# A change to a kernel

A Trainium2 kernel in raw Bass. Each change is traced through the code before it is run; then its result is given, and at the end why.

## The inputs

The reference program's inputs, by name, type and shape:

~~~text
L0_attn_hidden_states: float32 [4, 512, 512]
L0_attn_Wq: float32 [512, 2048]
L0_attn_Wk: float32 [512, 2048]
L0_attn_Wv: float32 [512, 2048]
L0_attn_Wo: float32 [2048, 512]
L0_attn_bo: float32 [512]
L0_ffn_gate_w: float32 [8, 512]
L0_ffn_gate_proj_w: float32 [8, 256, 512]
L0_ffn_up_proj_w: float32 [8, 256, 512]
L0_ffn_down_proj_w: float32 [8, 512, 256]
L0_c: float32 [4, 512]
L0_wmod: float32 [512, 3072]
L1_attn_W_in: float32 [1024, 512]
L1_attn_W_out: float32 [512, 1024]
L1_attn_A_theta: float32 [2, 512, 16]
L1_attn_B_real: float32 [2, 512, 16]
L1_attn_B_imag: float32 [2, 512, 16]
L1_attn_C_real: float32 [2, 512, 16]
L1_attn_C_imag: float32 [2, 512, 16]
L1_attn_norm_w: float32 [512]
L1_ffn_w_gate: float32 [512, 2048]
L1_ffn_w_up: float32 [512, 2048]
L1_ffn_w_down: float32 [2048, 512]
L1_c: float32 [4, 512]
L1_wmod: float32 [512, 3072]
~~~

## The kernel

This version passes the check below. Parts that the changes do not touch are left out, as marked.

~~~python
import math
from contextlib import ExitStack
import concourse.bass as bass
from concourse import mybir
F32 = mybir.dt.float32
F32R = mybir.dt.float32r
BF16 = mybir.dt.bfloat16
I32 = mybir.dt.int32
U32 = mybir.dt.uint32
ALU = mybir.AluOpType
ACT = mybir.ActivationFunctionType
AX_X = mybir.AxisListType.X
P = 128
NB = 4
S = 512
H = 512
NT = S // P
NC = H // P
GA = 8
GE = 8
# ... lines 21 to 28 left out
R_GA0, R_GB0, R_G1, R_R1, R_GB1, R_SB0, R_CB0 = range(7)
N_ROWS = 7
# ... lines 31 to 38 left out
STATS = [(2, 0), (2, 1), (2, 2), (2, 3), ("y", 0), (3, 0), ("y", 1), (3, 1), ("y", 2), (3, 2), ("y", 3), (3, 3)]
# ... lines 40 to 44 left out
MT = P
SLOTS = (2 * NB * S + GE * (MT - 1)) // MT
HS_ROWS = GE * CAP + NB * S
ZERO_ROWS = HS_ROWS // (4 * (GA - 2))
# ... lines 49 to 51 left out
NY = 4
NS = 8
SPARE = NY * P
# ... lines 55 to 121 left out
RING = plan_ring()
# ... lines 123 to 131 left out
    tail = tail_of(stage, g, b)
# ... lines 133 to 157 left out
def build(nc, x_in, wa, wbe, wdn, winout, coef, cT, wmod0, wmod1, gwT, bo, norm_w, out, rows_d_):
    rows_d = nc.dram_tensor("mod_rows_d", (N_ROWS, NB, H), F32, kind="Internal").ap()
    hs_d = nc.dram_tensor("hs_d", (HS_ROWS, HP), F32, kind="Internal").ap()
    u_d = nc.dram_tensor("u_d", (SPARE + NB * S, H), F32, kind="Internal").ap()
    ws_d = nc.dram_tensor("ws_d", (GE, 2, 6, P, 512), F32, kind="Internal").ap()
    with ExitStack() as ctx:
        def sb(name, shape, dt=F32):
            return ctx.enter_context(nc.sbuf_tensor(name, shape, dt))
        def sem(name):
            return ctx.enter_context(nc.semaphore(name))
# ... lines 168 to 170 left out
        row = sb("row", [P, 2, H])
        xnb = sb("xnb", [P, NT * HP])
        xn = xnb[:, 0:NT * H].rearrange("p (t n) -> p t n", t=NT)
        ident = sb("ident", [P, P])
        modc = sb("modc", [P, 4, 2, NC, NB])
        scT = sb("scT", [P, 2, NC, NB])
        cTs = sb("cTs", [P, 2, NC, NB])
        kcoef = sb("kcoef", [P, 8])
        gcol = sb("gcol", [P, NC, NB])
        st6 = sb("st6", [P, NT, 6])
        mv = sb("mv", [P, NT, 2])
        ve = sb("ve", [P, NT])
        tiny = sb("tiny", [P, 1])
        na = sb("na", [P, NT])
# ... lines 185 to 191 stand in the diff
        gwr = sb("gwr", [P, NC, 8])
        m4 = sb("m4", [P, 2, NT])
        mark = sb("mark", [1, len(MOD_PARTS)])
        def shared(makers):
            outs = []
            for maker in makers:
                with ExitStack() as part:
                    outs.append(maker(lambda name, shape, dt=F32: part.enter_context(
                        nc.sbuf_tensor(name, shape, dt))))
            return outs
        def over_hT(a):
            return (a("hg", [P, 3, HP]), a("hts", [P, 2, 2, NC, MT], F32R), a("sgs", [P, 2, 256]),
                    a("pps", [P, 2, 256]), a("at", [P, 2, 2, 2, MT], F32R),
                    a("mst", [P, 8, 1024]), a("tab", [1, 5, TABW], I32), a("sm", [P, NS, 4]))
        (hT, hF, (hg, hts, sgs, pps, at, mst, tab, sm)) = shared(
            [lambda a: a("hT", [P, 2, NC, NB * S], F32R), lambda a: a("hF", [P, NC, NB * S]), over_hT])
        hold1 = sb("hold1", [P, 16384])
        def weights(a):
# ... lines 210 to 215 stand in the diff
            return a("before_x0", [P, 4096]), a("x0", [P, 2, NT, H])
        def over_h1(a):
# ... lines 218 to 225 stand in the diff
        def over_a(a):
            return (a("kt", [P, 2, 2, 256], F32R), a("vt", [P, 2, 2, 2, VW], F32R), a("qt", [P, 2, 2, S], F32R),
                    a("ot", [P, 2, 2, S], F32R), a("kvb", [P, 2, 2, P], F32R), a("rr", [P, 2, S]),
                    a("bor", [P, H]), a("colrow", [NB, H]), a("kvs", [P, 2, VW]))
        def over_ot(a):
            return a("before_num", [P, 5136]), a("num", [P, 2, S])
# ... lines 232 to 245 stand in the diff
        wq = W1b[:, 0:2048].rearrange("p (s c n) -> p s c n", s=2, c=NC)
        wo = W1b[:, 2048:4096].rearrange("p (s c n) -> p s c n", s=2, c=2)
        esp = W2[:, :].rearrange("p (x s n) -> p x s n", x=2, s=2)
# ... lines 249 to 254 stand in the diff
        def scratch(at_, *shape):
            size = math.prod(shape)
            v = stage[:, 1, at_:at_ + size]
# ... lines 258 to 262 left out
        pmask, base, desc = scratch(0, NT + 1, 8), scratch(40, 8), scratch(48, 8)
# ... lines 264 to 285 left out
        bank = [ctx.enter_context(nc.psum_tensor(f"bank{i}", [P, 512], F32)) for i in range(8)]
# ... lines 287 to 309 left out
        row_stored = [sem(f"mod_row_stored{i}") for i in range(N_ROWS)]
# ... lines 311 to 320 left out
        ring_read = sem("ring_read")
        ring_done = sem("ring_done")
# ... lines 323 to 367 left out
        at_lo = sem("b_act_lo")
        dn_full = sem("b_down_full")
        y_evac = sem("b_slot_out_weighted")
# ... lines 371 to 377 stand in the diff
        m_loaded = sem("m_loaded")
        m_scaled = sem("m_scaled")
        m_full = sem("m_full")
# ... lines 381 to 403 left out
        def _(sp):
            sp.dma_start(cTs[:, :, :, :], cT).then_inc(c_loaded, 16)
            def mod_load(i):
                if i > 0:
                    sp.wait_ge(ring_full, RING[("mod", i - 1, "row")] + 1)
                layer, part = MOD_PARTS[i]
                sp.dma_start(mw[:, :], (wmod0, wmod1)[layer][part]).then_inc(mw_loaded, 16)
# ... lines 411 to 414 left out
            def wa_slice(g, j):
                raw(split_a_at(g, j), stage[:, j % 2, :],
                    wa[bass.ds(g, 1), :, j, :].rearrange("a p n -> p (a n)")).then_inc(stage_full[j % 2], 16)
            def we_slice(g, j):
                if j < 3:
                    dst = stage[:, j % 2, :]
                    src = wbe[bass.ds(g - 1, 1), :, j * 1024:(j + 1) * 1024].rearrange("a p n -> p (a n)")
                else:
                    dst = stage[:, 1, :].rearrange("p (e n) -> p e n", e=2)
                    src = wbe[GE - 2:GE, :, bass.ds((g - 1) * 512, 512)].rearrange("e p n -> p e n")
                raw(split_e_at(g, j), dst, src).then_inc(stage_full[j % 2], 16)
            def we_store(g, j):
                x = j % 2
                sp.wait_ge(split_done, split_e_at(g, j) + 1)
                for half in (HI, LO):
# ... lines 430 to 433 left out
                    else:
                        sp.dma_start(ws_d[GE - 2:GE, half, bass.ds(g - 1, 1), :, :].rearrange("e a p n -> p (e a) n"),
                                     esp[:, x, half, :].rearrange("p (e n) -> p e n", e=2).bitcast(F32)) \
                            .then_inc(e_stored[x], 16)
            def zero_rows(g, b):
                sp.wait_ge(zero_ready, 1)
                dst = hs_d[bass.ds(((g - 1) * NB + b) * ZERO_ROWS, ZERO_ROWS), :]
                sp.dma_start(dst.rearrange("(p r) n -> p (r n)", p=P).rearrange("p (k m) -> p k m", k=8),
                             bor[:, 0:ZW].unsqueeze(1).to_broadcast([P, 8, ZW])).then_inc(zero_done, 16)
            def load_x_again(b):
                if b < 2:
                    sp.wait_ge(e_stored[0], 64 * (GA - 2))
                    sp.wait_ge(e_stored[1], 64 * (GA - 2))
                else:
# ... lines 448 to 460 stand in the diff
                    sp.wait_ge(ring_done, RING[("tail", *LAST_A)] + NT)
                elif e == 1:
                    sp.wait_ge(ring_full, RING[("tail", *LAST_A)] + NT)
                    sp.wait_ge(sc_done[1], 16 * 2 * NT)
                    sp.wait_ge(w_all, 16)
                else:
                    end = sp.value_load(tab[0:1, TAB_END, e - 2:e - 1], min_val=1, max_val=SLOTS)
                    sp.wait_ge(w_all, 16 * e)
                    sp.wait_ge(dn_full, end)
                sp.dma_start(WB[:, e % 2, :, :].bitcast(F32).rearrange("p s (c n) -> p (s c) n", n=512),
                             ws_d[e].rearrange("s c p n -> p (s c) n")).then_inc(w_all, 16)
            def mrow_load(b):
                if b == 0:
                    sp.wait_ge(split_done, BASE_D)
                    sp.wait_ge(row_stored[R_CB0], 16)
                    sp.wait_ge(row_stored[R_SB0], 16)
                else:
                    sp.wait_ge(xn_ready, ln_index(1, b - 1) + 1)
                for k, kind in enumerate((R_CB0, R_SB0)):
                    sp.dma_start(mrow[:, k, :], rows_d[kind, b, :].partition_broadcast(P)).then_inc(bmrow_full, 16)
            def wd_slice(g, j):
                raw(split_d_at(g, j), stage[:, j % 2, :],
                    wdn[bass.ds(g, 1), :, j, :].rearrange("a p n -> p (a n)")).then_inc(stage_full[j % 2], 16)
            def pro():
                for part in (SA, CA):
                    sp.dma_start(wm[:, part, :], wmod0[part]).then_inc(wm_loaded[part], 16)
# ... lines 487 to 491 left out
                sp.dma_start(bor[:, :], bo.partition_broadcast(P)).then_inc(bo_loaded, 16)
            def step_a(g, b):
# ... lines 494 to 508 left out
                if last:
                    if b == 0:
                        load_x_again(0)
# ... lines 512 to 527 stand in the diff
                    we_slice(g, 1)
                if b == 1:
                    we_slice(g, 2)
                    we_store(g, 0)
# ... lines 532 to 536 left out
                    wa_slice(g + 1, 1)
                    we_store(g, 3)
                if b == 3:
                    wa_slice(g + 1, 2)
# ... lines 541 to 551 stand in the diff
                load_expert(2)
# ... lines 553 to 558 stand in the diff
                    load_expert(e)
            def back():
# ... lines 561 to 567 stand in the diff
                        crow_load(0)
                wd_slice(0, 2)
                wd_slice(0, 3)
            def crow_load(b):
                if b == 0:
                    sp.wait_ge(row_stored[R_R1], 16)
                else:
                    sp.wait_ge(y_read, NT * b)
                sp.dma_start(crow[:, :], rows_d[R_R1, b, :].partition_broadcast(P)).then_inc(crow_full, 16)
# ... lines 577 to 588 left out
            def store(b):
                sp.wait_ge(ring_done, RING[("tail", "D", GD - 1, b)] + NT)
                sp.dma_start(out[b].rearrange("(t p) n -> p t n", p=P),
                             x[:, b * NT:(b + 1) * NT, :]).then_inc(out_stored, 16)
            def epi():
                store(3)
                sp.wait_ge(out_stored, 16 * NB)
                for stored in row_stored:
                    sp.wait_ge(stored, 16)
            walk(sp, pro, step_a, front, slots, back, step_c, step_d, epi)
        @block.tensor
        def _(pe):
# ... lines 601 to 608 left out
            def ring_slot(n, par):
                if not (isinstance(n, int) and n < 2):
                    pe.wait_ge(ring_read, n - 1)
                return TAIL[par]
            def par_of(stage, g, b, t):
                base = RING[("tail", stage, g if isinstance(g, int) else 1, b)]
# ... lines 615 to 627 left out
            def ln_part(ln, i):
# ... lines 629 to 635 left out
                if t == 0:
                    pe.wait_ge(ring_read, n if k == 2 or b == 0 else n - 1)
# ... lines 638 to 640 left out
            def need_h(k, b):
                pe.wait_ge(ring_done, ln_end(k, b))
# ... lines 643 to 673 left out
            def mod_products(g, b, place):
                for i, use in mod_uses(g, b, place):
# ... lines 676 to 678 left out
                    else:
                        pe.wait_ge(ring_read, RING[("mod", i, "row")] + 1)
# ... lines 681 to 686 left out
            def pro():
# ... lines 688 to 690 left out
                for part in (SA, CA):
                    pe.wait_ge(wm_loaded[part], 16)
                    mod_product(bank[part], wm[:, part, :], 0).then_inc(mrow_full, 1)
# ... lines 694 to 826 left out
            def down(i):
                pe.wait_ge(at_lo, i + 1)
                if i >= 2:
                    pe.wait_ge(y_evac, i - 1)
# ... lines 831 to 847 left out
            def back():
                pe.wait_ge(m_scaled, 8)
                for half, banks in ((0, (0, 1)), (1, (4, 5))):
                    if half == 0:
                        pe.wait_ge(s_p, SLOTS)
# ... lines 853 to 860 left out
            def step_c(b):
                if b == 0:
                    pe.wait_ge(m_lo, 4)
                    pe.wait_ge(y_evac, SLOTS)
                pe.wait_ge(dg_lo, NC * (b + 1))
                for t in range(NT):
# ... lines 867 to 870 left out
                    if n < 2:
                        pe.wait_ge(ring_read, ln_at(2, 0, 2 + n) + 1)
                    else:
                        pe.wait_ge(res_read, n - 1)
                    for c in range(NC):
                        if t == 0:
                            pe.wait_ge(ring_done, ln_at(2, b, c) + 1)
# ... lines 878 to 928 left out
        def _(act):
            def load_row(stage_, g, b):
                kind = {"A": R_GA0, "D": R_GB1}[stage_]
                if b == 0 and isinstance(g, int) and g == (GA - 1 if stage_ == "A" else 0):
                    act.wait_ge(row_stored[kind], 16)
                if stage_ == "A":
# ... lines 935 to 941 stand in the diff
                    act.wait_ge(ring_read, RING[("tail", stage_, g - 1, b + 2)] + NT)
                else:
                    act.wait_ge(ring_read, g * (NB * NT) + (RING[("tail", stage_, 1, b + 2)] - 2 * NB * NT + NT))
                act.dma_start(row[:, b % 2, :], rows_d[kind, b, :].partition_broadcast(P)) \
                    .then_inc(row_full[b % 2], 16)
            def wsplit(count, j, dst):
                act.wait_ge(stage_full[j % 2], count)
                act.activation(dst, stage[:, j % 2, :], ACT.Copy).then_inc(split_hi, 1)
            def split_a(g, j):
                dst = (W1a[:, 0:1024], W1a[:, 1024:2048], W1b[:, 0:1024], W1b[:, 2048:3072])[j]
                if isinstance(g, int) and g == 0:
                    wsplit(16 * (j // 2 + 1), j, dst)
# ... lines 954 to 957 left out
            def split_d(g, j):
                w = (W1a, W1a, W1b, W1b)[j] if j < 4 else None
                dst = w[:, (j % 2) * 2048:(j % 2) * 2048 + 1024] if j < 4 else \
                    W2[:, (j - 4) * 1024:(j - 3) * 1024]
                wsplit(g * 48 + (8 * BASE_D + 16 * (j // 2 + 1)), j, dst)
            def ln_out(ln, half):
# ... lines 964 to 969 left out
                elif k == 1:
                    act.wait_ge(ring_done, RING[("mod", 8, "col")] + 1)
                if n0 > 0:
                    act.wait_ge(ring_read, n0)
                for i in range(2):
                    ln_out_chunk(ln, 2 * half + i)
            def ln_out_chunk(ln, c):
# ... lines 977 to 979 left out
                if n >= 2:
                    act.wait_ge(ring_done, n - 1)
                if k == 1:
                    act.activation(hF[:, c, b * S:(b + 1) * S], TAIL[n % 2][:, :], ACT.Copy) \
                        .then_inc(ring_read, 1)
                    return
                act.activation(tmp[:, n % 2, :], ln_bank(n)[:, :], ACT.Identity,
                               scale=modc[:, k, 1, c, b:b + 1], bias=modc[:, k, 0, c, b:b + 1]) \
                    .then_inc(ring_read, 1)
                act.wait_ge(ring_read, n + 1)
# ... lines 990 to 1010 left out
            def out_hi(s, pair):
                act.wait_ge(o_num, s * 2 + (pair - 1))
                act.activation(ot[:, HI, pair, :], num[:, pair, :], ACT.Copy).then_inc(o_hi, 1)
            def num_out(s, pair):
# ... lines 1015 to 1019 left out
                act.activation(num[HD:P, pair, :], low[HD:P, :], ACT.Copy).then_inc(n_out, 1)
            def step_a(g, b):
# ... lines 1022 to 1048 left out
                if b == 1 and not (first or last):
                    for stored in row_stored:
                        act.wait_ge(stored, 16)
# ... lines 1052 to 1058 left out
                for pair in range(2):
# ... lines 1060 to 1062 left out
                    act.activation(qt[:, HI, pair, :], bank[pair][:, :], ACT.Relu).then_inc(pj_hi, 1)
                    if pair == 0:
# ... lines 1065 to 1067 left out
                        for i in range(2):
                            act.activation(kvs[:, i, :], KV[i][:, VW:2 * VW], ACT.Copy).then_inc(kv_part, 1)
# ... lines 1070 to 1178 left out
            def step_c(b):
                for t in range(NT):
# ... lines 1181 to 1185 left out
                    act.activation(sqj[:, :], bank[YB[n % 5]][:, :], ACT.Square,
                                   accum_out=csum[:, n:n + 1]).then_inc(y_sq, 1)
# ... lines 1188 to 1195 left out
            def step_d(g, b):
# ... lines 1197 to 1207 left out
                for r in range(4):
# ... lines 1209 to 1219 left out
                    act.activation(hh[:, r, :], bank[r % 2][:, :], ACT.Silu).then_inc(d_silu, 1)
# ... lines 1221 to 1250 left out
        def _(dve):
# ... lines 1252 to 1255 left out
            def seq(ins, which):
                chain[which] += 1
                link(ins, {"ln": ln_chain, "p": pchain, "rt": rt_chain}[which], chain[which])
            def take(n, par, after_act=False):
                if after_act:
                    dve.wait_ge(ring_read, n)
                dve.wait_ge(ring_full, n + 1)
                if not (isinstance(n, int) and n < 2):
                    dve.wait_ge(ring_done, n - 1)
# ... lines 1265 to 1268 left out
                    seq(dve.tensor_tensor(na[:, :], ve[:, :], rstd[:, :], ALU.mult), "ln")
# ... lines 1270 to 1273 left out
            def ln_stats(k, b, tiles):
                if 0 in tiles:
                    if k == 0:
                        dve.wait_ge(x_in_s[b], 16)
                    else:
                        dve.wait_ge(ring_done, RING[("tail", "A", GA - 1, b)] + NT)
# ... lines 1280 to 1286 left out
                seq(dve.tensor_scalar(ve[:, :], mv[:, :, 1], EPS, None, ALU.add), "ln")
# ... lines 1288 to 1299 left out
            def apply_rows(b):
                dve.wait_ge(bmrow_full, 32 * (b + 1))
                if b == 1:
                    dve.wait_ge(e_stored[0], 64 * (GA - 2))
                    dve.wait_ge(e_stored[1], 64 * (GA - 2))
# ... lines 1305 to 1312 stand in the diff
                for t in range(NT):
                    chain["ln"] += 1
                    dve.wait_ge(ln_chain, chain["ln"])
# ... lines 1316 to 1318 left out
            def routing_constants():
                dve.wait_ge(split_done, BASE_D)
                seq(dve.memset(pmask[:, NT, :], 0.0), "rt")
                seq(dve.tensor_scalar(base, iota8[:, :], float(CAP), None, ALU.mult), "rt")
# ... lines 1323 to 1335 left out
            def logits(b):
                n = RING[("rt", b)]
                dve.wait_ge(ring_read, n)
                dve.wait_ge(ring_full, n + 1)
                dve.tensor_copy(lg[:, :, :], TAIL[n % 2][:, 0:NT * 8].rearrange("p (t e) -> p t e", t=NT)) \
                    .then_inc(ring_read, 1)
                dve.wait_ge(ring_read, n + 1)
# ... lines 1343 to 1367 left out
            def positions(b):
                n = RING[("pf", b)]
                dve.wait_ge(ring_read, n)
# ... lines 1371 to 1373 left out
                dve.tensor_tensor(base, base, TAIL[n % 2][:, NT * 8:(NT + 1) * 8], ALU.add).then_inc(ring_read, 1)
# ... lines 1375 to 1380 left out
            def slot_table():
# ... lines 1382 to 1384 left out
                dve.wait_ge(ring_read, RING[("pf", NB - 1)] + 1)
# ... lines 1386 to 1408 left out
            def pro():
# ... lines 1410 to 1413 left out
                dve.memset(vt[:, :, LO, :, P:VW].bitcast(F32), 0.0).then_inc(aconst, 1)
# ... lines 1415 to 1417 left out
                for part in (SA, CA):
                    dve.wait_ge(mrow_full, part + 1)
                    dve.tensor_copy(prow[:, part, :], bank[part][0:NB, :]).then_inc(mrow_copied, 1)
# ... lines 1421 to 1427 left out
                for c in range(NC):
                    dve.wait_ge(h_hi, c + 1)
                    dve.tensor_tensor(hT[:, LO, c, 0:S], tmp[:, c % 2, :], hT[:, HI, c, 0:S].bitcast(F32),
                                      ALU.subtract).then_inc(ring_done, 1)
# ... lines 1432 to 1464 left out
            def tail_evac(stage_, g, b, t):
# ... lines 1466 to 1473 left out
                xt = x[:, tb * NT + t, :]
# ... lines 1475 to 1494 left out
                else:
                    dve.tensor_tensor(tmp[:, par, :], TAIL[par][:, :], row[:, tb % 2, :], ALU.mult) \
                        .then_inc(ring_read, 1)
            def invert(s, pair, halves=(0, 1)):
                dve.wait_ge(n_out, s * 2 + (pair - 1))
                for half in halves:
                    h = slice(half * 256, (half + 1) * 256)
                    dve.reciprocal(rr[:, pair, h], rr[:, pair, h]).then_inc(r_rec, 1)
# ... lines 1503 to 1506 left out
            def sum_states(s):
                for pair in range(2):
                    dve.wait_ge(kv_part, s * 2 + (pair + 1))
                    dve.tensor_tensor(kvs[:, pair, :], KV[pair][:, 0:VW], kvs[:, pair, :], ALU.add).then_inc(kv_sum, 1)
# ... lines 1511 to 1514 left out
            def step_a(g, b):
# ... lines 1516 to 1519 left out
                for t in range(NT):
# ... lines 1521 to 1523 left out
                    dve.tensor_tensor(vt[:, t % 2, LO, :, 0:P],
                                      bank[t % 2][:, 256:512].rearrange("p (a n) -> p a n", a=2),
                                      vt[:, t % 2, HI, :, 0:P].bitcast(F32), ALU.subtract).then_inc(pj_lo, 1)
# ... lines 1527 to 1574 left out
                if first and b == 3:
                    tuple_coefficients()
                    dve.wait_ge(acc_begun, 1)
                    dve.memset(bor[:, :], 0.0).then_inc(zero_ready, 1)
# ... lines 1579 to 1602 left out
            def slots():
# ... lines 1604 to 1607 left out
                def product(i):
# ... lines 1609 to 1611 left out
                    dve.tensor_tensor(pps[:, i % 2, :].rearrange("p (k n) -> p k n", k=2),
                                      sgs[:, i % 2, :].rearrange("p (k n) -> p k n", k=2),
                                      bank[i % 2][:, :].rearrange("p (k u n) -> p k u n", k=2, u=2)[:, :, 1, :],
                                      ALU.mult).then_inc(s_p, 1)
                def act_lo(i):
                    dve.wait_ge(at_hi, i + 1)
                    dve.tensor_tensor(at[:, i % 2, LO, :, :], bank[5][:, 0:2 * MT].rearrange("p (k n) -> p k n", k=2),
                                      at[:, i % 2, HI, :, :].bitcast(F32), ALU.subtract).then_inc(at_lo, 1)
                def tokens(i):
                    dve.wait_ge(hg_full[i % 3], 16 * (i // 3 + 1))
# ... lines 1622 to 1636 stand in the diff
                    if i >= 1:
                        act_lo(i - 1)
                    if i + 1 < SLOTS:
                        rows_lo(i + 1)
# ... lines 1641 to 1644 left out
                act_lo(SLOTS - 1)
                weighted(SLOTS - 1)
            def diagonals():
                for b in range(NB):
                    for c in range(NC):
                        dve.wait_ge(dg_hi, b * NC + c + 1)
# ... lines 1651 to 1659 stand in the diff
                col = column((k, b))
                for t in range(NT):
                    last = dve.bn_stats(st6[:, t, :], x[:, b * NT + t, :])
                seq(last, "ln")
                for t in range(NT):
                    last = dve.bn_aggr(cmv[:, col + t, :], st6[:, t, :])
                seq(last, "ln")
            def c_scales(*whats):
# ... lines 1668 to 1672 left out
                    seq(dve.tensor_scalar(cve[:, lo:mid], cmv[:, lo:mid, 1], EPS, None, ALU.add), "ln")
# ... lines 1674 to 1678 left out
                seq(dve.tensor_scalar(r.bitcast(I32), v.bitcast(I32), -0.5, MAGIC, ALU.mult, ALU.add), "ln")
                for _ in range(3):
                    seq(dve.tensor_tensor(a_, v, r, ALU.mult), "ln")
                    seq(dve.scalar_tensor_tensor(out=a_, in0=a_, scalar=-0.5, in1=r, op0=ALU.mult, op1=ALU.mult), "ln")
                    seq(dve.scalar_tensor_tensor(out=r, in0=a_, scalar=1.5, in1=r, op0=ALU.add, op1=ALU.mult), "ln")
                if lns:
                    dve.scalar_tensor_tensor(out=cnm[:, lo:mid], in0=cmv[:, lo:mid, 0], scalar=-1.0, in1=crs[:, lo:mid],
                                             op0=ALU.mult, op1=ALU.mult).then_inc(c_scaled, len(lns))
            def matrix_lo(half):
                for j in range(2):
                    m = 2 * half + j
                    dve.wait_ge(m_hi, m + 1)
                    dve.tensor_tensor(M[:, LO, m, :], bank[((0, 1), (4, 5))[half][j]][:, :], M[:, HI, m, :].bitcast(F32),
# ... lines 1692 to 1703 stand in the diff
                dve.tensor_tensor(x[:, n, :], TAIL[t % 2][:, :], x[:, n, :], ALU.add).then_inc(res_read, 1)
            def normed(b, tiles):
                dve.wait_ge(crow_full, 16 * (b + 1))
                col = column(("y", b))
                for t in tiles:
                    n = NT * b + t
                    dve.scalar_tensor_tensor(out=yn[:, t, :], in0=bank[YB[n % 5]][:, :],
                                             scalar=crs[:, col + t:col + t + 1], in1=crow[:, :], op0=ALU.mult,
                                             op1=ALU.mult).then_inc(y_read, 1)
            def add_normed(b, t):
                n = NT * b + t
                dve.wait_ge(y_read, n + 1)
                dve.tensor_tensor(x[:, n, :], x[:, n, :], yn[:, t, :], ALU.add).then_inc(c_add, 1)
# ... lines 1717 to 1736 left out
            def step_d(g, b):
# ... lines 1738 to 1742 left out
                for r in range(4):
                    dve.wait_ge(du_full, s * 4 + (r + 1))
                    dve.wait_ge(d_silu, s * 4 + (r + 1))
                    dve.tensor_tensor(hh[:, r, :], hh[:, r, :], bank[4 + r % 2][:, :], ALU.mult).then_inc(d_h, 1)
# ... lines 1747 to 1801 left out
        def _(pool):
# ... lines 1803 to 1823 left out
            def passed(n):
                pool.wait_ge(ring_done, n)
                pool.wait_ge(ring_read, n + 1)
                pool.memset(mark[:, 0:1], 0.0).then_inc(ring_done, 1)
            def ln_out(ln, half):
# ... lines 1829 to 1831 left out
                for i in range(2):
# ... lines 1833 to 1838 left out
                    lo_part(hT[:, LO, c, hs], tmp[:, n % 2, :], hT[:, HI, c, hs]).then_inc(ring_done, 1)
            def add_tail(tail, n0):
                ts, tg, tb = tail
                key = RING[("tail", ts, tg if isinstance(tg, int) else 1, tb)]
                for t in range(NT):
                    if ts == "A" and not (isinstance(tg, int) and tg == GA - 1):
                        pool.wait_ge(ring_done, n0 + t)
                        pool.wait_ge(ring_read, n0 + (t + 1))
                        pool.tensor_tensor(mark[:, 2:3], mark[:, 0:1], mark[:, 1:2], ALU.add).then_inc(ring_done, 1)
                        continue
                    pool.wait_ge(ring_read, n0 + t + 1)
                    xt = x[:, tb * NT + t, :]
                    if ts == "A":
                        pool.wait_ge(x0_loaded[X0_AT[tb]], X0_COUNT[tb])
                        pool.tensor_tensor(xt, x0[:, X0_AT[tb], t, :], tmp[:, (key + t) % 2, :], ALU.add) \
                            .then_inc(ring_done, 1)
                        continue
                    pool.tensor_tensor(xt, xt, tmp[:, (key + t) % 2, :], ALU.add).then_inc(ring_done, 1)
# ... lines 1857 to 1860 left out
            def pro():
                pool.memset(ident[:, :], 0.0).then_inc(zeroed, 1)
                pool.wait_ge(zeroed, 1)
                pool.affine_select(out=ident[:, :], in_=ident[:, :], compare_op=ALU.not_equal, fill=1.0, base=0,
# ... lines 1865 to 1875 stand in the diff
                chained(pool.memset(ones[:, :], 1.0))
                pool.wait_ge(gw_loaded, 16)
                pool.affine_select(out=upper[:, :], in_=ones[:, :], compare_op=ALU.is_gt, fill=0.0, base=0,
                                   pattern=[[1, P]], channel_multiplier=-1).then_inc(routing_consts, 1)
# ... lines 1880 to 1884 left out
            def gate(v):
                sign = prow[:, SIGN, :]
# ... lines 1887 to 1891 left out
            def mod_out(g, b, place):
                for i, use in mod_uses(g, b, place):
                    n = RING[("mod", i, use)]
                    layer, part = MOD_PARTS[i]
                    pool.wait_ge(ring_read, n + 1)
                    if use == "col":
                        k, sc = 2 * layer + COL_KIND[layer, part] // 2, COL_KIND[layer, part] % 2
                        pool.tensor_scalar(modc[:, k, sc, :, :],
                                           tmp[:, n % 2, 0:16].rearrange("p (c b) -> p c b", c=NC),
                                           float(sc), None, ALU.add).then_inc(ring_done, 1)
                    else:
                        pool.memset(mark[:, i:i + 1], 0.0).then_inc(ring_done, 1)
            def mod_rows(g, b):
                for i in MOD_FINISH[b]:
                    kind, v = ROW_KIND[MOD_PARTS[i]], mod_row[i]
                    pool.wait_ge(ring_done, RING[("mod", i, "col" if MOD_PARTS[i] in COL_KIND else "row")] + 1)
                    if kind == R_GB1:
                        pool.wait_ge(row_stored[R_R1], 16)
# ... lines 1910 to 1913 left out
                    if kind == R_R1:
                        pool.dma_start(rows_d[R_G1], v).then_inc(row_stored[R_G1], 16)
                        v = prow[:, SIGN, :]
                        pool.dma_start(v, norm_w.partition_broadcast(NB)).then_inc(nw_loaded, 16)
                        pool.wait_ge(nw_loaded, 16)
                        chained(pool.tensor_tensor(v, v, prow[:, GATE1, :], ALU.mult))
                    pool.dma_start(rows_d[kind], v).then_inc(row_stored[kind], 16)
            def scatter(b):
# ... lines 1922 to 1926 left out
                for t in range(NT):
                    for k in range(2):
                        n = b * NT + t
                        pool.indirect_dma_start(out=places[:, :],
                                                out_offset=bass.IndirectOffsetOnAxis(ap=pos[:, k, n:n + 1], axis=0),
                                                in_=hb[b][:, t, k:k + HP - 1], in_offset=None).then_inc(sc_done[b], 16)
# ... lines 1933 to 1965 left out
            def front():
# ... lines 1967 to 1975 left out
                ln_out((1, 3), 1)
                passed(RING[("pf", 2)])
                scatter(2)
# ... lines 1979 to 1993 stand in the diff
                    for j in range(max(0, i - NY + 1), i):
                        pool.wait_ge(us_done[j % NY], added(j) if j < NY else first + (added(j) - 16))
# ... lines 1996 to 2018 stand in the diff
                ln_out((2, 0), 1)
            def add_normed(b, t):
                n = NT * b + t
                pool.wait_ge(y_read, n + 1)
                pool.tensor_tensor(x[:, n, :], x[:, n, :], yn[:, t, :], ALU.add).then_inc(p_add, 1)
            def ln_chunk(ln, c):
# ... lines 2025 to 2027 left out
                hs = slice(b * S, (b + 1) * S)
                lo_part(hT[:, LO, c, hs], tmp[:, n % 2, :], hT[:, HI, c, hs]).then_inc(ring_done, 1)
# ... lines 2030 to 2069 left out
def kernel(**inputs):
# ... lines 2071 to 2106 left out
    rows_d = nc.dram_tensor("rows_d", (6, NB, H), F32, kind="Internal").ap()
# ... lines 2108 to 2110 left out
~~~

## The check

Each version is built for the chip and then run in the instruction-level simulator with its race detector on. The run must end, and the outputs must be finite and agree with the reference within bounds. A version can fail by a data race, a semaphore race, a deadlock, NaN or inf, wrong values, a read of memory that it has not written, or a refusal by the build. The simulator fills memory that was never written with NaN and refuses most reads of bytes that still belong to an earlier tile. The race detector takes semaphore waits and drains, with what follows from them, as order. Queue order serves between TensorE's matmuls and transposes, except in the row-tile case below; on another engine it does not order a compute instruction's write after an earlier compute instruction's read, whatever the distance. It also counts as data races, when nothing orders them, two engines on one PSUM bank and 32-partition quadrant, reads included; two matmuls from different row tiles of one tiling mode into one bank and quadrant; and two Pool instructions in which different Q7 cores both read or both write the same 16 partitions, the cores being counted from each operand's start partition. A wait on an engine's compute instruction covers its earlier compute instructions. Most reads of SBUF or PSUM bytes last written under another tensor's name are refused, padding included.

## Change 1, to the kernel above

~~~diff
--- before.py
+++ after.py
@@ -185,7 +185,7 @@
         rstd = sb("rstd", [P, NT])
         ssum = sb("ssum", [P, NT])
         pos = sb("pos", [P, 2, NB * NT], I32)
-        idc = sb("idc", [P, NB * NT + NY, 2], I32)
+        idc = sb("idc", [P, NB * NT + NY], I32)
         upper = sb("upper", [P, P])
         ones = sb("ones", [P, P])
         iota8 = sb("iota8", [P, 8])
@@ -210,6 +210,8 @@
             return a("W1a", [P, 4096], F32R), a("W2", [P, 4096], F32R), a("w2_pad", [P, 16]), a("W1b", [P, 4096], F32R)
         def over_w2(a):
             return a("before_xw", [P, 4096]), a("xw", [P, NT, H])
+        def over_u(a):
+            return a("before_u", [P, 6144]), a("u0", [P, NT, H])
         def over_mods(a):
             return a("before_mw", [P, 4096]), a("mw", [P, NC * H]), a("prow", [NB, 4, H])
         def over_x0(a):
@@ -218,8 +220,8 @@
             return a("before_h1", [P, 6144]), a("h1", [P, NT, HP])
         def over_diag(a):
             return a("before_dg", [P, 8208]), a("dg", [P, NB, 2, NC, P], F32R)
-        ((W1a, W2, _, W1b), WB, (_, xw), (_, mw, prow), (_, x0), (_, h1), (_, dg)) = shared(
-            [weights, lambda a: a("WB", [P, 2, 2, 3072], F32R), over_w2, over_mods, over_x0, over_h1, over_diag])
+        ((W1a, W2, _, W1b), WB, (_, xw), (_, u0), (_, mw, prow), (_, x0), (_, h1), (_, dg)) = shared(
+            [weights, lambda a: a("WB", [P, 2, 2, 3072], F32R), over_w2, over_u, over_mods, over_x0, over_h1, over_diag])
         hold2 = sb("hold2", [P, 12304])
         def over_pro(a):
             return a("before_wm", [P, 2064]), a("wm", [P, 2, NC * H])
@@ -232,14 +234,14 @@
         def over_front(a):
             return a("h2", [P, 2, NT, HP])
         def over_slots(a):
-            return a("before_yt", [P, 4128]), a("yt", [P, NY, H]), a("gbt", [P, NY, H])
+            return a("before_yt", [P, 4128]), a("yt", [P, NY, H])
         def over_c(a):
             return (a("M_", [P, 4096], F32R), a("crow", [P, H]), a("sqj", [P, S], BF16), a("yn", [P, NT, S]),
-                    a("between_cmv", [P, 8224 - 4096 - 512 - 256 - 2048]), a("cmv", [P, len(STATS) * NT, 2]),
+                    a("grow", [P, 2, H]), a("between_cmv", [P, 8224 - 4096 - 512 - 256 - 2048 - 1024]), a("cmv", [P, len(STATS) * NT, 2]),
                     a("cst", [P, 4, len(STATS) * NT]), a("csum", [P, NB * NT]))
         def over_d(a):
             return (a("hh", [P, 4, S]), a("mx", [P, S]), a("fl", [P, 6, S], BF16), a("ad", [P, 4, 2, S], F32R))
-        ((_, wm), (kt, vt, qt, ot, kvb, rr, bor, colrow, kvs), (_, num), h2, (_, yt, gbt), (M_, crow, sqj, yn, _, cmv, cst, csum),
+        ((_, wm), (kt, vt, qt, ot, kvb, rr, bor, colrow, kvs), (_, num), h2, (_, yt), (M_, crow, sqj, yn, grow, _, cmv, cst, csum),
          (hh, mx, fl, ad)) = shared([over_pro, over_a, over_ot, over_front, over_slots, over_c, over_d])
         hold3 = sb("hold3", [P, 9232])
         wkv = W1a[:, :].rearrange("p (s c n) -> p s c n", s=2, c=NC)
@@ -249,6 +251,8 @@
         M = M_[:, :].rearrange("p (s c n) -> p s c n", s=2, c=NC)
         gud = [w[:, :].rearrange("p (r s u c n) -> p r s u c n", r=2, s=2, u=2, c=NC) for w in (W1a, W1b)]
         wdd = W2[:, :].rearrange("p (s r n) -> p s r n", s=2, r=4)
+        ub = [u0, yn]
+        gate_row = [grow[:, 0, :], grow[:, 1, :], row[:, 0, :], row[:, 1, :]]
         cve, crs, cna, cnm = (cst[:, i, :] for i in range(4))
         hb = [xnb[:, :].rearrange("p (t n) -> p t n", t=NT), h1[:, :, :], h2[:, 0, :, :], h2[:, 1, :, :]]
         mrow = stage[:, 0, :].rearrange("p (k n) -> p k n", k=2)
@@ -371,7 +375,9 @@
         id_ready = sem("token_numbers_ready")
         ud_stored = sem("b_sum_begun")
         sm_done = sem("b_slot_tokens_copied")
-        gb_full = [sem(f"b_slot_gates_gathered{i}") for i in range(NY)]
+        grow_full = sem("b_gate_rows_loaded")
+        u_dve = sem("b_sum_added_by_vector")
+        u_pool = sem("b_sum_added_by_pool")
         us_done = [sem(f"b_slot_out_added{i}") for i in range(NY)]
         turn = sem("b_slot_turn")
         x_back = [sem(f"b_x_loaded{b}") for b in range(NB)]
@@ -448,13 +454,16 @@
                     sp.wait_ge(ring_done, RING[("tail", "A", GA - 1, {2: 0, 3: 2}[b])] + NT)
                 sp.dma_start(x0[:, X0_AT[b], :, :], x_in[b].rearrange("(t p) n -> p t n", p=P)) \
                     .then_inc(x0_loaded[X0_AT[b]], 16)
-            def begin_sum(b):
-                if b == 0:
-                    sp.dma_start(u_d[0:SPARE, :].rearrange("(k p) n -> p k n", p=P),
-                                 bor[:, :].unsqueeze(1).to_broadcast([P, NY, H])).then_inc(ud_stored, 16)
-                sp.wait_ge(ring_done, RING[("tail", "A", GA - 1, b)] + NT)
-                sp.dma_start(u_d[SPARE + b * S:SPARE + (b + 1) * S, :].rearrange("(t p) n -> p t n", p=P),
-                             x[:, b * NT:(b + 1) * NT, :]).then_inc(ud_stored, 16)
+            def begin_sum(i):
+                rows = SPARE if i == NB else S
+                dst = u_d[SPARE + i * S:SPARE + (i + 1) * S, :] if i < NB else u_d[0:SPARE, :]
+                sp.dma_start(dst.rearrange("(k p) n -> p k n", p=P),
+                             bor[:, :].unsqueeze(1).to_broadcast([P, rows // P, H])).then_inc(ud_stored, 16)
+            def gate_rows():
+                sp.wait_ge(row_stored[R_GB0], 16)
+                sp.wait_ge(ring_read, RING[("tail", "A", GA - 1, 3)] + NT)
+                for b in range(NB):
+                    sp.dma_start(gate_row[b], rows_d[R_GB0, b, :].partition_broadcast(P)).then_inc(grow_full, 16)
             def load_expert(e):
                 if e == 0:
                     sp.wait_ge(pj_full, 6 * NB * GA)
@@ -512,16 +521,16 @@
                         load_x_again(1)
                     if b == 1:
                         mrow_load(0)
+                        for i in range(NB + 1):
+                            begin_sum(i)
                         sp.wait_ge(row_stored[R_G1], 16)
                         for b_ in range(NB):
                             sp.dma_start(gcol[:, :, b_], rows_d[R_G1, b_, :].rearrange("(c p) -> p c", p=P),
                                          allow_slow_non_contiguous=True).then_inc(gcol_full, 16)
                     if b == 2:
                         load_x_again(2)
-                        begin_sum(0)
                     if b == 3:
                         mrow_load(1)
-                        begin_sum(1)
                     return
                 if b == 0:
                     we_slice(g, 0)
@@ -541,11 +550,9 @@
                 zero_rows(g, b)
             def front():
                 load_x_again(3)
-                begin_sum(2)
                 mrow_load(2)
                 mrow_load(3)
                 load_expert(0)
-                begin_sum(3)
                 load_expert(1)
             def slots():
                 sp.wait_ge(tab_ready, 1)
@@ -553,6 +560,7 @@
                 for i in range(8):
                     sp.dma_start(mst[:, i, :], winout[i]).then_inc(m_loaded, 16)
                 load_expert(3)
+                gate_rows()
                 wd_slice(0, 0)
                 wd_slice(0, 1)
                 for e in range(4, GE):
@@ -561,7 +569,10 @@
                 for i in range(SLOTS - NY, SLOTS):
                     sp.wait_ge(us_done[i % NY], added(i))
                 for b in range(NB):
-                    sp.dma_start(x[:, b * NT:(b + 1) * NT, :],
+                    if b >= 2:
+                        sp.wait_ge(u_dve, 2 * (b - 1))
+                        sp.wait_ge(u_pool, 2 * (b - 1))
+                    sp.dma_start(ub[b % 2][:, :, :],
                                  u_d[SPARE + b * S:SPARE + (b + 1) * S, :].rearrange("(t p) n -> p t n", p=P)) \
                         .then_inc(x_back[b], 16)
                     if b == 0:
@@ -935,7 +946,8 @@
                     if b >= 2:
                         act.wait_ge(ring_read, RING[("tail", "A", GA - 1, b - 2)] + NT)
                 elif isinstance(g, int) and g == 0 and b < 2:
-                    act.wait_ge(ring_read, RING[("tail", "A", GA - 1, b + 2)] + NT)
+                    act.wait_ge(u_dve, 2 * NB)
+                    act.wait_ge(u_pool, 2 * NB)
                 elif b >= 2:
                     act.wait_ge(ring_read, ring_at(stage_, g, b - 2) + NT)
                 elif isinstance(g, int):
@@ -1305,8 +1317,9 @@
                 if b >= 2:
                     dve.wait_ge(nn_full, 2 * NB * GA)
                 if b == 0:
-                    dve.wait_ge(id_ready, 4)
-                dve.tensor_copy(hb[b][:, :, 1:3].bitcast(I32), idc[:, b * NT:(b + 1) * NT, :])
+                    dve.wait_ge(id_ready, 2)
+                dve.tensor_copy(hb[b][:, :, 1:3].bitcast(I32),
+                                idc[:, b * NT:(b + 1) * NT].unsqueeze(2).to_broadcast([P, NT, 2]))
                 for t in range(NT):
                     dve.scalar_tensor_tensor(out=xn_of(1, b)[:, t, :], in0=x[:, b * NT + t, :], scalar=mv[:, t, 0:1],
                                              in1=mrow[:, 0, :], op0=ALU.subtract, op1=ALU.mult).then_inc(ln_chain, 1)
@@ -1622,15 +1635,14 @@
                     if i >= NS:
                         dve.wait_ge(us_done[i % NY], added(i - NS))
                     dve.tensor_tensor(sm[:, i % NS, 0:1], hg[:, i % 3, 0:1], hg[:, i % 3, HP - 1:HP], ALU.add)
-                    dve.tensor_tensor(sm[:, i % NS, 1:3].bitcast(I32), hg[:, i % 3, 1:3].bitcast(I32),
-                                      idc[:, NB * NT + i % NY, :], ALU.max).then_inc(sm_done, 1)
+                    dve.tensor_tensor(sm[:, i % NS, 1:2].bitcast(I32), hg[:, i % 3, 1:2].bitcast(I32),
+                                      idc[:, NB * NT + i % NY:NB * NT + i % NY + 1], ALU.max).then_inc(sm_done, 1)
                 def weighted(i):
                     dve.wait_ge(dn_full, i + 1)
-                    dve.wait_ge(gb_full[i % NY], 16 * (i // NY + 1))
                     if i >= NY:
                         dve.wait_ge(us_done[i % NY], added(i - NY))
-                    dve.scalar_tensor_tensor(out=yt[:, i % NY, :], in0=bank[6 + i % 2][:, :], scalar=sm[:, i % NS, 0:1],
-                                             in1=gbt[:, i % NY, :], op0=ALU.mult, op1=ALU.mult).then_inc(y_evac, 1)
+                    dve.tensor_scalar(yt[:, i % NY, :], bank[6 + i % 2][:, :], sm[:, i % NS, 0:1], None,
+                                      ALU.mult).then_inc(y_evac, 1)
                 rows_lo(0)
                 tokens(0)
                 for i in range(SLOTS):
@@ -1651,9 +1663,18 @@
                         dve.scalar_tensor_tensor(out=dg[:, b, LO, c, :], in0=ident[:, :], scalar=gcol[:, c, b:b + 1],
                                                  in1=dg[:, b, HI, c, :].bitcast(F32), op0=ALU.mult,
                                                  op1=ALU.subtract).then_inc(dg_lo, 1)
+            def add_sum(b):
+                dve.wait_ge(x_back[b], 16)
+                dve.wait_ge(grow_full, 16 * NB)
+                for t in range(2):
+                    seq(dve.tensor_tensor(ub[b % 2][:, t, :], ub[b % 2][:, t, :], gate_row[b], ALU.mult), "ln")
+                for t in range(2):
+                    xt = x[:, b * NT + t, :]
+                    dve.tensor_tensor(xt, xt, ub[b % 2][:, t, :], ALU.add).then_inc(u_dve, 1)
             def c_stats(k, b):
                 if k == 2:
-                    dve.wait_ge(x_back[b], 16)
+                    dve.wait_ge(u_dve, 2 * (b + 1))
+                    dve.wait_ge(u_pool, 2 * (b + 1))
                 else:
                     dve.wait_ge(c_add, 2 * (b + 1))
                     dve.wait_ge(p_add, 2 * (b + 1))
@@ -1692,12 +1713,16 @@
                                       ALU.subtract).then_inc(m_lo, 1)
             def back():
                 diagonals()
+                add_sum(0)
                 c_stats(2, 0)
                 c_scales((2, 0))
                 matrix_lo(0)
+                add_sum(1)
                 c_stats(2, 1)
                 c_scales((2, 1))
+                add_sum(2)
                 matrix_lo(1)
+                add_sum(3)
             def gated(b, t):
                 n = NT * b + t
                 dve.wait_ge(res_full, n + 1)
@@ -1865,11 +1890,8 @@
                                    pattern=[[-1, P]], channel_multiplier=1).then_inc(const_ready, 1)
                 pool.dma_start(gwr[:, :, :], gwT).then_inc(gw_loaded, 16)
                 last = NB * NT
-                pool.iota(idc[:, 0:last, 0], pattern=[[P, last]], base=SPARE, channel_multiplier=1).then_inc(id_ready, 1)
-                pool.iota(idc[:, 0:last, 1], pattern=[[1, NB], [0, NT]], base=R_GB0 * NB, channel_multiplier=0) \
-                    .then_inc(id_ready, 1)
-                pool.iota(idc[:, last:last + NY, 0], pattern=[[P, NY]], base=0, channel_multiplier=1).then_inc(id_ready, 1)
-                pool.iota(idc[:, last:last + NY, 1], pattern=[[0, NY]], base=0, channel_multiplier=0).then_inc(id_ready, 1)
+                pool.iota(idc[:, 0:last], pattern=[[P, last]], base=SPARE, channel_multiplier=1).then_inc(id_ready, 1)
+                pool.iota(idc[:, last:last + NY], pattern=[[P, NY]], base=0, channel_multiplier=1).then_inc(id_ready, 1)
                 split_a(0, 2)
                 split_a(0, 3)
                 chained(pool.memset(mark[:, :], 0.0))
@@ -1979,15 +2001,8 @@
                 passed(RING[("rt", 3)])
                 passed(RING[("pf", 3)])
                 scatter(3)
+            turns = [0]
             def slots():
-                gates = rows_d.rearrange("k b n -> (k b) n")
-                def gather_gates(i):
-                    pool.wait_ge(sm_done, i + 1)
-                    if i >= NY:
-                        pool.wait_ge(y_evac, i - NY + 1)
-                    pool.indirect_dma_start(out=gbt[:, i % NY, :], out_offset=None, in_=gates[:, :],
-                                            in_offset=bass.IndirectOffsetOnAxis(
-                                                ap=sm[:, i % NS, 2:3].bitcast(I32), axis=0)).then_inc(gb_full[i % NY], 16)
                 def add_out(i):
                     if i > NY:
                         first = pool.value_load(tab[0:1, TAB_FIRST, i:i + 1], min_val=0, max_val=16)
@@ -1996,23 +2011,29 @@
                         turns[0] += 1
                         pool.tensor_tensor(mark[:, 3:4], mark[:, 1:2], mark[:, 2:3], ALU.add).then_inc(turn, 1)
                         pool.wait_ge(turn, turns[0])
+                    pool.wait_ge(sm_done, i + 1)
                     pool.wait_ge(y_evac, i + 1)
                     pool.indirect_dma_start(out=u_d[:, :],
                                             out_offset=bass.IndirectOffsetOnAxis(
                                                 ap=sm[:, i % NS, 1:2].bitcast(I32), axis=0),
                                             in_=yt[:, i % NY, :], in_offset=None,
                                             compute_op=ALU.add).then_inc(us_done[i % NY], 16)
-                turns = [0]
-                for stored in (row_stored[R_GA0], row_stored[R_GB0]):
-                    pool.wait_ge(stored, 16)
                 pool.wait_ge(ud_stored, 16 * (NB + 1))
-                gather_gates(0)
-                gather_gates(1)
                 for i in range(SLOTS):
-                    if i + 2 < SLOTS:
-                        gather_gates(i + 2)
                     add_out(i)
+            def add_sum(b):
+                pool.wait_ge(x_back[b], 16)
+                pool.wait_ge(grow_full, 16 * NB)
+                for t in range(2, NT):
+                    turns[0] += 1
+                    ut = ub[b % 2][:, t, :]
+                    pool.tensor_tensor(ut, ut, gate_row[b], ALU.mult).then_inc(turn, 1)
+                    pool.wait_ge(turn, turns[0])
+                    xt = x[:, b * NT + t, :]
+                    pool.tensor_tensor(xt, xt, ut, ALU.add).then_inc(u_pool, 1)
             def back():
+                for b in range(NB):
+                    add_sum(b)
                 split_d(0, 0)
                 split_d(0, 1)
                 ln_out((2, 0), 0)
~~~

### Trace

1. Hunks in order.
 - `idc` goes from `[P, 20, 2]` to `[P, 20]`.
 - `over_u` puts `u0` in hold1 at words 6144..8192.
 - `gbt` leaves `over_slots`; `grow` `[P, 2, H]` enters `over_c`, with the filler reduced by 1024.
 - `ub` and `gate_row` are aliases of `u0`, `yn`, `grow`, `row`.
 - `gb_full` goes; `grow_full`, `u_dve`, `u_pool` come.
 - `begin_sum` writes zeros from `bor`, five DMAs at step_a(GA-1, 1).
 - `gate_rows` is called in SP slots after `load_expert(3)`.
 - `back` loads u into `ub[b % 2]`.
 - ACT `load_row` for D waits on `u_dve` and `u_pool`.
 - `id_ready` drops from 4 to 2, and the token numbers are broadcast.
 - `tokens` and `weighted` shrink; `add_sum` appears on DVE and Pool; `c_stats(2, b)` waits on both counts.
 - Pool loses two iotas and `gather_gates`.

2. Layout of hold2. `M_` is 0..4096, `crow` ..4608, `sqj` ..4864, `yn` ..6912, `grow` ..7936. The filler is 8224-7936=288, so `cmv` stays at 8224. `yt` is 4128..6176, clear of `grow`. From `before_num` = 5136, `VW` comes to 130, so `rr` is 6672..7696 and `bor` 7696..8208. Thus `grow` overlaps `rr` and `bor`. In hold1 `u0` lies in the second half of `W2` and at the start of WB slot 1; `dg` starts at 8208 and is untouched. Space does not grow.

3. Is `bor` valid for the early `begin_sum`? `dve.memset(bor[:, :], 0.0).then_inc(zero_ready, 1)` happens in the first g; SP has waited for `zero_ready` in `zero_rows` before step GA-1. Destinations: i=0..3 cover rows 512..2560 with k=4, and i=4 covers 0..512 with k=4. Every row of `u_d` is written, and Pool waits `ud_stored` 80 before the first accumulate. Closed.

4. Can `gate_rows` overwrite `bor` while a `begin_sum` DMA still reads it? SP never waits `ud_stored`, and the Trainium skill's DMA page says one queue does not order two DMAs. An order can come through `load_expert(3)`: `dn_full` reaches `TAB_END` of expert 1. There are 39 slots for 8 experts, so two experts end near slot 8 to 10. `down(6)` needs `y_evac` 5, that is `weighted(4)`, which waits `us_done` for slot 0, issued by Pool after `ud_stored` 80. So an end of 7 or more orders the write. An end below 7 would need a strongly unbalanced routing; it is the weak link of this chain. For `rr`, the wait on the last stage A tail in `ring_read` follows the attention work.

5. `row` as gates 2 and 3: its last stage A readers are tails b=2 and b=3, each with a `ring_read` increment. `gate_rows` waits the tail (GA-1, 3)+NT. D's overwrite, g=0 and b<2, waits `u_dve` 8 and `u_pool` 8, covering both engines' reads. If ACT called this load before its matrix work there could be a cycle; the call is in a left-out line, and no printed line shows one.

6. Tokens. First trip: `sm[:, 0, 1:2]` is the max of the gathered number and `idc[:, 16]`. Real rows carry at least SPARE=512, while a zero row gets p from the spare area. Slot 5 uses column 17, base 128. The last, slot 38, uses column 18, base 256. Both header columns of `hb` receive the token number. `id_ready` 2 matches the two remaining iotas.

7. Removing `gb_full` also removes a wait: is DVE's read of `sm[:, i % NS, 0:1]` in `weighted(i)` still ordered after its write? The Vector page warns that a same-engine read may be stale. `weighted(i)` waits `dn_full` i+1; PE's `down(i)` waits `at_lo` i+1, issued by DVE after `tokens(i)`, and a wait covers earlier instructions. Closed. The new `tensor_scalar` has one PSUM tensor and an SBUF pointer scalar, which is legal. Reuse of `sm` for i>=8 waits `us_done` of slot i-8, whose scatter follows both `sm_done` and `y_evac`.

8. Loads into `ub`. SP first waits for the last four slots' additions, hence for `yt` reads and for PE's reads of WB. b=0 fills `u0`, b=1 fills `yn`. b=2 waits both counts at 2, b=3 at 4; each is two increments per b, so the earlier readers of the same buffer are done. `x` is no longer reloaded: it keeps the stage A result, and no printed shared list contains it. The sum becomes x + gate * u, with gate row b as in the old index `R_GB0 * NB + b`.

9. `add_sum` on DVE: the products go through `seq`, whose chain orders them before the adds. On Pool each product increments `turn` and is waited for; `turns` is now shared, so counting continues from the slots. Tiles split 0,1 and 2,3, and `c_stats(2, b)` waits 2(b+1) on both, so no tile is read half done.

10. Cycle check in `back`. Pool does all four sums before `split_d(0, 0)`. Sum 3 needs `x_back[3]`, which needs `u_dve` 4, after `matrix_lo(0)`. That waits `m_hi`, from ACT after PE's half 0, and PE's printed waits there are `m_scaled` and `s_p`. DVE's `add_sum(2)` needs `x_back[2]`, only counts of 2. A cycle would need ACT to run its stage C LayerNorm output before the matrix evacuation; ACT's order is left out.

11. Later reuse. `normed(0)` overwrites `yn`, which Pool reads in sum 3. Counts of 8 are waited in `c_stats(2, 3)`; its place relative to `normed(0)` is left out, though `STATS` lists (2, 3) ahead of ("y", 0). The low half of `W2` over `u0` is written by Pool's later splits. `wd_slice(0, 2)` follows the SP loop, and the slice 4 chain passes `split_done` from Pool after its sums. DVE's read of `u0` for b=2 needs a further wait; ACT's `load_row` for D waits `u_dve` 8, though its call is left out. No printed line shows an unordered pair.

12. Weighing: removed waits have replacements, shapes and values agree, and writers exist for `u0`, `yn`, `grow`, `row`. The riskiest new access is the `grow` write over `bor`, closed by `dn_full` in `load_expert(3)` for ordinary routing; next is the reuse of `yn`, closed if `c_stats(2, 3)` precedes `normed(0)`. The forecast is a pass, with a data race as the main alternative.

Verdict before the run: it passes the check (chance of passing: 68 in 100).

### Result

The version passed the check. It also gave the right result on a Trainium2 chip.

## Why change 1 passed

A near version read memory that it had not written, or went out of bounds:

~~~text
RuntimeError: Attempt to read data for sbuf tensor h1 (id: 58) accessed memory that's potentially conflicting with
  - x0 (line 199, 
~~~

From that version to this one:

~~~diff
--- before.py
+++ after.py
@@ -1319,5 +1319,6 @@
                 if b == 0:
                     dve.wait_ge(id_ready, 2)
-                dve.tensor_copy(hb[b][:, :, 1:2].bitcast(I32), idc[:, b * NT:(b + 1) * NT].unsqueeze(2))
+                dve.tensor_copy(hb[b][:, :, 1:3].bitcast(I32),
+                                idc[:, b * NT:(b + 1) * NT].unsqueeze(2).to_broadcast([P, NT, 2]))
                 for t in range(NT):
                     dve.scalar_tensor_tensor(out=xn_of(1, b)[:, t, :], in0=x[:, b * NT + t, :], scalar=mv[:, t, 0:1],
~~~

Both choices of a token are scattered from one row: `in_=hb[b][:, t, k:k + HP - 1]`. For k=0 the slice covers words 0 to HP-2, and for k=1 words 1 to HP-1, so both slices read words 1 and 2. The old `idc` pair filled both words, with the token number and the gate row number. With one number per token left, `.unsqueeze(2).to_broadcast([P, NT, 2])` still writes words 1 and 2, although `tokens` now takes only `hg[:, i % 3, 1:2]` as the row number; word 2 has to be written because the scatter reads it.

The near version wrote only `1:2`. `hb[1]` is `h1`, which starts at word 6144 of a region where `x0` fills 4096 to 8192. Word 2 of a header there was last written as `x0`, and the simulator refused a read of `h1` conflicting with `x0`. The message does not name the reader; it is likely the scatter for b=1. `hb[0]` is `xnb`, in no printed shared list, which fits `h1` being the tensor named.

The deciding rule comes from the check and the message: most reads of SBUF bytes last written under another tensor's name are refused. That `x0` overlaps `h1`, and that both slices read word 2, comes from the code. What the near version would do on a chip was not run; the passing version was right there.

The trace in hindsight. Step 6 touches the real risk with "Both header columns of `hb` receive the token number", but never asks who reads word 2, nor cites the scatter slices or the earlier `x0` bytes under `h1`; step 12 ranks other accesses as riskiest. The pass is therefore only partly explained. Step 4's numbers hold: 5112 // 128 = 39 slots, and an end of 7 or more orders the `grow` write after the `begin_sum` reads of `bor`. Steps 5, 10 and 11 rested on left-out ACT, DVE and Pool order; the run showed no race or deadlock there.

To carry over. When a per-row header is narrowed from a pair to one value, list every slice that later reads the row, including words whose value is no longer used, and check that each word is written under that tensor's own name, above all where the buffer shares space with an earlier tensor.
